# Gated scan layer with a shared expert and top-two routed experts

A Trainium2 kernel in raw Bass, and a series of changes to it. Each change is traced through the code, then its result is given.

The kernel handles eight sequences of 512 tokens, then 43 slots of 256, 128 or 64 routed rows. For each sequence the scalar engine normalises x and writes its F16 high half, the vector engine subtracts that to get the low half, the tensor engine transposes both and projects them in three passes, and the vector engine runs the scan, the top-two choice and the splits of the shared expert's hidden units. Weights of nine sets are loaded to `stage`, scaled by powers of two taken from their sums of squares, and kept in `W` as high and low halves. Rings of four PSUM banks and two or four hidden buffers carry the units between engines. Counting semaphores order the engines; several, such as `ev_act` and `y_ps`, start four above the unit count because of `RING`.

## The inputs

The reference program's inputs, by name, type and shape:

~~~text
L0_attn_x: float32 [8, 512, 256]
L0_attn_Wg: float32 [256, 256]
L0_attn_bg: float32 [256]
L0_attn_Wv: float32 [256, 256]
L0_attn_bv: float32 [256]
L0_attn_Wd: float32 [256, 256]
L0_attn_bd: float32 [256]
L0_ffn_Wg: float32 [8, 256]
L0_ffn_bg: float32 [8]
L0_ffn_bias: float32 [8]
L0_ffn_W1: float32 [8, 1024, 256]
L0_ffn_b1: float32 [8, 1024]
L0_ffn_W2: float32 [8, 256, 1024]
L0_ffn_b2: float32 [8, 256]
L0_ffn_Ws1: float32 [1024, 256]
L0_ffn_bs1: float32 [1024]
L0_ffn_Ws2: float32 [256, 1024]
L0_ffn_bs2: float32 [256]
~~~

## The kernel

This version passes the check below. Parts that the changes do not touch are left out, as marked.

~~~python
from contextlib import ExitStack, contextmanager
import concourse.bass as bass
from concourse import mybir
F32, F16, I32, U32 = mybir.dt.float32, mybir.dt.float16, mybir.dt.int32, mybir.dt.uint32
ALU, ACT, AX = mybir.AluOpType, mybir.ActivationFunctionType, mybir.AxisListType
P = 128
SEQS, SEQ, D, H, E = 8, 512, 256, 1024, 8
TOKENS = SEQS * SEQ
TPB = SEQ // P
KD, KH = D // P, H // P
ROWS, MID, LOW = 256, 128, 64
NA, NB, NC = 28, 8, 7
SLOTS = NA + NB + NC
FIRST = NA // 2
SIZES = (ROWS,) * FIRST + (MID,) + (ROWS, LOW, ROWS, MID) * (NC - 1) + (ROWS, ROWS, LOW, MID)
DEEP = 4
LIST = E * TOKENS + 4 * ROWS
NW = E + 1
HALF = KD * H
WSET = 4 * HALF
GATES = 3 * D
GCOL = GATES + E
XSCALE = 256.0
TOP = 2.0 ** 14
EXPONENT = 0x7F800000
SMALLEST = float(48 << 23)
EPS = 1e-5
SATURATED = 17.5
RING = 4
AHEAD = 3
PROJ = 6
WIDE = 2
WARM = 24
EVENTS = PROJ + KH
EV_A, H_A, S_A = SEQS * EVENTS, SEQS * KH, 2 * SEQS
UNITS = {ROWS: KH, MID: KH // 2, LOW: KH // 2}
COLUMN = {ROWS: 0, MID: NA, LOW: NA + NB}
assert [SIZES.count(r) for r in (ROWS, MID, LOW)] == [NA, NB, NC]
PER = 45
NPAR = 12
SPREAD = {None: (10, 11, 13, 14, 16, 18, 20), SEQS - 2: (9, 10, 11, 12, 13, 14, 15), SEQS - 1: (3, 4, 5, 5, 6, 7, 8)}
FIXED = NA - 1
TAIL = SLOTS - FIXED
FREE = -(-(TOKENS - (E - 1) * (ROWS - 1)) // ROWS)
# ... lines 45 to 51 left out
def ahead(n, c):
    return Slot(n, c, ROWS, n, n * KH, (n - c % DEEP) * 8 + 32, (n - c % 2) * 16 + 32)
def order(n):
    if not 0 <= n < SLOTS:
        return None
    past = SIZES[:n]
    dmas = [16 * max(r // P, 1) for r in SIZES[:n + 1]]
    return Slot(n, n, SIZES[n], past.count(SIZES[n]), sum(UNITS[r] for r in past), sum(dmas[n % DEEP::DEEP]),
                sum(dmas[n % 2::2]))
# ... lines 61 to 67 left out
    def mark(self, ins):
        ins.then_inc(self.sem, 1)
        self.k += 1
# ... lines 71 to 73 left out
    def loop(self, trips, per):
        start = self.k
        assert not self.base
        with self.eng.Fori(0, trips) as i:
            self.base, self.k = i * per + start, 0
            yield i
            assert self.k == per, self.k
        self.base, self.k = 0, start + trips * per
def layer(nc, x, w1, w2, gates, b1, b2, gbias, sbias, out):
    ctx = ExitStack()
    with ctx:
        def sb(name, shape, dt):
            return ctx.enter_context(nc.sbuf_tensor(name, shape, dt))
        def sem(name):
            return ctx.enter_context(nc.semaphore(name))
        xhl_dram = nc.dram_tensor("xhl_rows", (TOKENS + ROWS, 2 * D), F16, kind="Internal").ap()
        list_dram = nc.dram_tensor("lists", (LIST, 2), U32, kind="Internal").ap()
        W = sb("W", [P, NW * WSET], F16)
        PT = sb("PT", [P, NW, NPAR], F32)
# ... lines 93 to 148 left out
        a_gate, a_half = small[:, 72:73], small[:, 73:74]
        b1max, b1red = small[:, 80:89], small[:, 90:99]
        gb, gb2 = small[:, 100:108], small[:, 108:116]
        sbt = small[:, 116:122]
        count = small[:, 124:132]
        count_i, pad_i = small[:, 132:140].bitcast(I32), small[:, 140:148].bitcast(I32)
        pad, pad_end, room = small[:, 148:156], small[:, 156:164], small[:, 164:172]
        twos_i, twos = rt[:, 472:480].bitcast(I32), rt[:, 480:488]
        item_at, item_at_i = rt[:, 488:488 + TAIL], rt[:, 504:504 + TAIL].bitcast(I32)
        rest = arena[:, 7552:7680]
        ones_e, lows_e, mid_end, low_end = rest[:, 0:8], rest[:, 8:16], rest[:, 16:25], rest[:, 25:33]
        step_mid, step_low, both, room_low = rest[:, 33:42], rest[:, 42:50], rest[:, 50:58], rest[:, 58:66]
        ones_i, lows_i = rest[:, 66:74].bitcast(I32), rest[:, 74:82].bitcast(I32)
        item_sets, item_addr, item_used = (late[:, 193 + i * TAIL:193 + (i + 1) * TAIL] for i in range(3))
        scratch = small[:, 172:173]
        carry, ebase = small[:, 176:184], small[:, 184:192]
        one = small[:, 192:200]
        top_z = small[:, 200:208].rearrange("p (k t) -> p k t", k=2)
        top_t = small[:, 208:216]
        best = small[:, 216:220]
        place_f = small[:, 220:228]
        scratch_a, scratch_p = small[:, 228:229], small[:, 230:232]
# ... lines 171 to 186 left out
        bank = [ctx.enter_context(nc.psum_tensor(f"bank{i}", [P, 512], F32)) for i in range(8)]
        ps_e = bank[0:4]
        ps_y = bank[4:6]
        ps_t = bank[6]
        ps_t16 = ps_t[:, :].bitcast(F16)
        ps_low16 = [ps_e[i][:, :].bitcast(F16) for i in (3, 1)]
        ps_l = bank[7]
        x_in = [sem(f"x_in{i}") for i in range(2)]
        w_in = [[sem(f"w_in{l}{part}") for part in range(2)] for l in range(2)]
        gate_in, tab_in, bs2_in = sem("gate_in"), sem("tab_in"), sem("bs2_in")
        xhi_half, ghi_half, set_ok = sem("xhi_half"), sem("ghi_half"), sem("set_ok")
        const_ok = sem("const_ok")
        spare_ok = sem("spare_ok")
        spare_out = sem("spare_out")
        stage_used = [[sem(f"stage_used{l}{part}") for part in range(2)] for l in range(2)]
        gw_ok = sem("gw_ok")
        ssq_ok, norm_ok, scale_ok, whi_ok = sem("ssq_ok"), sem("norm_ok"), sem("scale_ok"), sem("whi_ok")
        var_ok, rs_ok, xs_ok, xhi_ok, xhl_ok = (sem(n) for n in ("var_ok", "rs_ok", "xs_ok", "xhi_ok", "xhl_ok"))
        b1_ok, iota_ok, bias_half = sem("b1_ok"), sem("iota_ok"), sem("bias_half")
        xhl_out = sem("xhl_out")
        xT_ps, xT_ok = sem("xT_ps"), sem("xT_ok")
# ... lines 208 to 236 left out
        def _(sp):
# ... lines 238 to 245 left out
            for l in range(2):
                for part in range(2):
                    load_w(l, part, 0)
            sp.dma_start(PT[:, :, 4:NPAR], b1).then_inc(tab_in, 16)
            sp.dma_start(gb, gbias[0].partition_broadcast(P)).then_inc(tab_in, 16)
            sp.dma_start(gb2, gbias[1].partition_broadcast(P)).then_inc(tab_in, 16)
# ... lines 252 to 261 left out
            def store_xhl(b):
                sp.wait_ge(xhl_ok, b + 1)
                sp.dma_start(xhl_v[b], xhl).then_inc(xhl_out, 16)
            def store_base(b):
                sp.wait_ge(y_ok, 2 * b + 2 + 2)
                sp.dma_start(out_v[b], chunks(acc, TPB)).then_inc(o_out, 16)
            def next_weights(n, l, part):
                sp.wait_ge(stage_used[l][part], n)
                load_w(l, part, n)
# ... lines 271 to 273 left out
            for b in range(SEQS):
                if b:
                    for part in range(2):
                        next_weights(b, 1, part)
                    store_base(b - 1)
                if b + 1 < SEQS:
                    store_xhl(b + 1)
                if b + 2 < SEQS:
                    sp.wait_ge(r_ok, 2 * b + 2)
                    load_x(b + 2)
                if 0 < b < SEQS - 1:
                    for part in range(2):
                        next_weights(b + 1, 0, part)
                if b == SEQS - 1:
                    sp.wait_ge(route_ok, 1)
                    first_at = sp.value_load(slot_at[0:1, 0:1], min_val=0, max_val=LIST - ROWS)
                    for u in range(2):
                        sp.wait_ge(list_out[u], SEQS // 2 * 2 * TPB * 16)
                    sp.wait_ge(spare_out, 64)
                    def set_of(s):
# ... lines 294 to 299 left out
                    def set_values(s):
                        w = set_of(s)
                        sp.dma_start(par[s.c][:, :].unsqueeze(1), PT[:, bass.ds(w, 1), :]).then_inc(par_in[s.c], 16)
                        sp.dma_start(b2rows[s.c][:, :].unsqueeze(1), b2[bass.ds(w, 1), :].partition_broadcast(
                            P)).then_inc(b2_in[s.c], 16)
                    for n in range(DEEP):
                        load_list(order(n), slot_rows, rows_list_in, None if n else first_at)
                    for n in range(2):
                        load_list(order(n), slot_adds, adds_list_in)
                        if n == 0:
                            sp.wait_ge(set_ok, NW - 1)
                        set_values(order(n))
                    store_base(b)
# ... lines 313 to 315 left out
            def values_of(s, s2):
# ... lines 317 to 320 left out
                if s2.n == FREE:
                    sp.wait_ge(set_ok, NW)
                set_values(s2)
            def adds_list(s, s2):
# ... lines 325 to 327 left out
            def low_weights(s, l, used):
                if s.kth == 0:
                    for part in range(2):
                        sp.wait_ge(stage_used[l][part], NW)
                else:
                    sp.wait_ge(y_ps, used.unit + used.units + H_A + RING)
                sp.dma_start((low_w1, low_w2)[l], W[:, bass.ds(set_of(s) * WSET + l * 2 * HALF, 2 * HALF)]).then_inc(
                    (low_w1_in, low_w2_in)[l], 16)
            def mid_weights(s, used):
                if s.kth == 0:
                    sp.wait_ge(r_ok, 2 * SEQS)
                else:
                    sp.wait_ge(ev_ps, used.unit + used.units + EV_A)
                sp.dma_start(mid_w1, W[:, bass.ds(set_of(s) * WSET, 2 * HALF)]).then_inc(mid_w1_in, 16)
            small = [order(n) for n in range(SLOTS) if SIZES[n] < ROWS]
            lows, mids = ([s for s in small if s.rows == r] for r in (LOW, MID))
            for n in range(SLOTS):
                s = order(n)
                if n == FIRST - 4:
                    sp.wait_ge(route_ok, 2)
                if n + 4 < SLOTS:
                    rows_list(s, order(n + 4))
                if n == 0:
                    for l in range(2):
                        for part in range(2):
                            next_weights(NW - 1, l, part)
                if n + 2 < SLOTS:
                    values_of(s, order(n + 2))
                if n == FIRST - 3:
                    mid_weights(mids[0], None)
                for l in range(2):
                    if n == FIRST - 2 + l:
                        low_weights(lows[0], l, None)
                for k in range(1, NC):
                    for l in range(2):
                        if n == lows[k - 1].n + 1 + l:
                            low_weights(lows[k], l, lows[k - 1])
                for k in range(1, NB):
                    if n == mids[k - 1].n + 1:
                        mid_weights(mids[k], mids[k - 1])
                if n + 2 < SLOTS:
                    adds_list(s, order(n + 2))
            sp.wait_ge(o_out, 16 * SEQS)
            for u in range(2):
                sp.wait_ge(add_out[u], order(SLOTS - 1 - u).added)
        @block.gpsimd
        def _(pool):
            own = Tally(pool, pool_own)
            def made(ins):
                own.mark(ins)
            made(pool.memset(neghalf, -0.5))
            made(pool.memset(half, 0.5))
            pool.memset(onesf[:, :], 2.0).then_inc(const_ok, 1)
            made(pool.memset(ident[:, :], 0.0))
            made(pool.memset(identf[:, :], 0.0))
# ... lines 383 to 402 left out
            def scatter(b, c):
# ... lines 404 to 407 left out
                else:
                    pool.wait_ge(ev_act, RING + b * EVENTS + SPREAD.get(b, SPREAD[None])[c - 1])
                pool.indirect_dma_start(
                    list_dram, bass.IndirectOffsetOnAxis(ap=place[u][:, c:c + 1], axis=0),
# ... lines 412 to 477 left out
        def _(act):
            A = nc.scalar.activation
# ... lines 480 to 496 left out
            def x_high(b):
                act.wait_ge(xs_ok, b)
                A(xhl[:, :, 0:D], chunks(xs, TPB), ACT.Copy).then_inc(xhi_ok, 1)
            def x_T(b, u, i):
                act.wait_ge(xT_ps, b * 2 + i + 1)
                A(xT[u][:, 2 * i:2 * i + 2, :], chunks(ps_t16, 2), ACT.Copy).then_inc(xT_ok, 1)
            def score(b):
                act.wait_ge(top_ok, b + 1)
                A(top_t, small[:, 200:208], ACT.Tanh, scale=0.5).then_inc(tanh_ok, 1)
            def projection(b, u, i):
                ch, g = divmod(i, 3)
                act.wait_ge(ev_ps, b * EVENTS + i + 1)
                if g == 0:
                    act.wait_ge(scanT_ps, b * 2 + 2)
                if i == 5:
                    act.wait_ge(scan_ok, b * 2 + 1)
                A((sg[ch], tv[ch], dec)[g], ps_e[(2 * u + i) % RING][:, :], ACT.Tanh,
                  bias=sbt[:, 2 * g + ch:2 * g + ch + 1], scale=(a_half, a_gate, a_half)[g]).then_inc(ev_act, 1)
            def gelu_wide(b, u, i):
                act.wait_ge(ev_ps, b * EVENTS + PROJ + i + 1)
                act.wait_ge(hhl_ok, b * KH + i + 1 + RING - WIDE)
                A(h32w[i % WIDE], ps_e[(2 * u + PROJ + i) % RING][:, :], ACT.Gelu, bias=PT[:, 0, 4 + i:5 + i],
                  scale=PT[:, 0, 0:1]).then_inc(ev_act, 1)
            def gelu(s, i, first=False):
                act.wait_ge(ev_ps, s.unit + i + EV_A + 1)
                act.wait_ge(hhl_ok, H_A + RING if first and i < RING else s.unit + i + H_A + 1)
                k, p, e = i % RING, par[s.c], KH // s.units
                r = s.rows if e > 1 else ROWS
                for jj in range(e):
                    c = slice(jj * r, (jj + 1) * r)
                    ins = A(h32[k][:, c], ps_e[k][:, c], ACT.Gelu, bias=p[:, 4 + e * i + jj:5 + e * i + jj],
                            scale=p[:, 0:1])
                ins.then_inc(ev_act, 1)
            def rows_T(s):
                act.wait_ge(rowsT_ps, s.n + 1)
                A(xgT_flat[s.u][:, 0:4 * s.rows], ps_t16[:, 0:4 * s.rows], ACT.Copy).then_inc(rowsT_ok, 1)
            def decay(b, ch):
                act.wait_ge(ev_act, RING + b * EVENTS + 3 * ch + 3)
                A(dec, dec, ACT.Identity, bias=half[:, 0:1], scale=0.499).then_inc(dec_ok, 1)
            def normed(b, u):
                act.wait_ge(rs_ok, b + 1)
                act.wait_ge(xhl_ok, b)
                for t in range(TPB):
                    ins = A(xs[:, t * D:(t + 1) * D], xt[u][:, t * D:(t + 1) * D], ACT.Identity, bias=shift[:, t:t + 1],
                            scale=rs[:, t:t + 1])
                ins.then_inc(xs_ok, 1)
            def opening():
                for i in range(2):
                    projection(0, 0, i)
                for part in range(2):
                    high_part(0, 0, part)
                projection(0, 0, 2)
                decay(0, 0)
                projection(0, 0, 3)
                projection(0, 0, 4)
                high_part(0, 1, 0)
                projection(0, 0, 5)
                act.wait_ge(spare_out, 64)
                act.wait_ge(set_ok, 1)
                gelu_wide(0, 0, 0)
                high_part(0, 1, 1)
                gelu_wide(0, 0, 1)
                decay(0, 1)
                score(0)
                gelu_wide(0, 0, 2)
                gelu_wide(0, 0, 3)
                normed(1, 1)
                gelu_wide(0, 0, 4)
                act.wait_ge(xhl_out, 16)
                x_high(1)
                for i in range(5, KH):
                    gelu_wide(0, 0, i)
                x_T(1, 1, 0)
            def sequence(b, u, last_=False):
                for i in range(PROJ):
                    projection(b, u, i)
                    if i in (2, 5):
                        decay(b, i // 3)
                    if i == 1:
                        if last_:
                            score(b)
                        squares(b, 0, 0)
                    if i == 4:
                        if not last_:
                            score(b)
                        squares(b, 0, 1)
                if last_:
                    act.wait_ge(xhl_out, 16 * SEQS)
                for i in range(KH):
                    gelu_wide(b, u, i)
                    if i in ((1, 2) if last_ else (0, 1)):
                        squares(b, 1, i - last_)
                    if i == 1 and not last_:
                        normed(b + 1, 1 - u)
                    if i == 2 and not last_:
                        act.wait_ge(xhl_out, b * 16 + 16)
                        x_high(b + 1)
                    if 0 <= i - 3 < 4:
                        high_part(b, (i - 3) // 2, (i - 3) % 2)
                if last_:
                    rows_T(order(0))
                else:
                    for i in range(2):
                        x_T(b + 1, 1 - u, i)
            nc.scalar.preload_act_table(ACT.Gelu)
            act.nop().then_inc(ev_act, RING)
            act.wait_ge(gate_in, 16)
            for part in range(2):
# ... lines 605 to 608 left out
            for t in range(TPB):
                A(xhl[:, t, 0:D], xt[0][:, t * D:(t + 1) * D], ACT.Identity, bias=shift[:, t:t + 1],
                  scale=rs[:, t:t + 1]).then_inc(xhi_half if t < TPB - 1 else xhi_ok, 1)
            act.wait_ge(scale_ok, 1)
            A(gw[:, 0, :, 0:D], chunks(graw, KD)[:, :, 0:D], ACT.Copy, scale=scl[:, 0:1]).then_inc(ghi_half, 1)
            x_T(0, 0, 0)
            A(gw[:, 0, :, D:GCOL], chunks(graw, KD)[:, :, D:GCOL], ACT.Copy, scale=scl[:, 0:1]).then_inc(whi_ok, 1)
            for part in range(4):
                squares(0, part // 2, part % 2)
# ... lines 618 to 623 left out
            def slot(s, turn1=None, turn2=None, first=False, part_of=None):
                act.wait_ge(par_in[s.c], (s.n - s.c) * 4 + 16)
                for j in range(KH):
                    gelu(s, j, first)
                    if part_of is not None and j in (1, 3, 5, 6):
                        part_of(NW - 1, *{1: (0, 0), 3: (0, 1), 5: (1, 0), 6: (1, 1)}[j])
                    if j == 4 and turn1 is not None:
                        rows_T(turn1)
                if turn2 is not None:
                    rows_T(turn2)
# ... lines 634 to 649 left out
        def _(dve):
            own = Tally(dve, dve_own)
            V = nc.vector
# ... lines 653 to 655 left out
            def scales(n):
                dve.wait_ge(norm_ok, 1 if n is None else n + 2)
                sums = ps_y[0][:, 0:4] if n is None or isinstance(n, int) and n == 0 else ps_l[:, 128:132]
                if isinstance(n, int) and n == 0:
                    own.mark(V.tensor_scalar(b1red, ps_y[0][:, 8:8 + NW], 0.5, None, ALU.mult))
                root_i, pw_i, scl_i = root.bitcast(I32), pw[:, 2:3].bitcast(I32), scl.bitcast(I32)
                seq(V.tensor_reduce(total, sums.rearrange("p (l q) -> p l q", q=2), AX.X, ALU.add))
                seq(V.tensor_scalar(total.bitcast(I32), total.bitcast(I32), SMALLEST, 0.5, ALU.max, ALU.mult))
                seq(V.tensor_scalar(root_i, total.bitcast(I32), EXPONENT, None, ALU.bitwise_and))
                V.tensor_scalar(scl_i[:, 0:2], root_i, -1.0, float((268 - 63) << 23), ALU.mult,
                                ALU.add).then_inc(scale_ok, 1)
                if n is None:
                    own.mark(V.tensor_scalar(a_gate, root[:, 0:1], 2.0 ** 63 / (TOP * XSCALE), None, ALU.mult))
                    own.mark(V.tensor_scalar(a_half, root[:, 0:1], 2.0 ** 62 / (TOP * XSCALE), None, ALU.mult))
                    return
                set_ = PT[:, bass.ds(n, 1), :].squeeze(1)
                seq(V.tensor_scalar(bound, root[:, 0:1], 2.0 ** 68, b1red[:, bass.ds(n, 1)], ALU.mult, ALU.add))
                own.mark(V.tensor_scalar(set_[:, 0:1], root[:, 0:1], 2.0 ** 63 / (TOP * XSCALE), None, ALU.mult))
                seq(V.tensor_scalar(pw_i, bound.bitcast(I32), EXPONENT, None, ALU.bitwise_and))
                own.mark(V.tensor_scalar(set_[:, 1:2].bitcast(I32), pw_i, -1.0, float(268 << 23), ALU.mult, ALU.add))
                if isinstance(n, int) and n == NW - 1:
                    own.settle()
                V.tensor_scalar(set_[:, 2:3], root[:, 1:2], 2.0 ** 63 / TOP ** 2, pw[:, 2:3], ALU.mult,
                                ALU.mult).then_inc(set_ok, 1)
            def low_part(n, l, part):
                dve.wait_ge(whi_ok, n * 4 + 2 + 2 * l + part)
                o = n * WSET + l * 2 * HALF + part * HALF // 2
                ins = V.scalar_tensor_tensor(out=W[:, bass.ds(o + HALF, HALF // 2)],
                                             in0=stage[l][:, part * HALF // 2:(part + 1) * HALF // 2],
                                             scalar=scl[:, l:l + 1], in1=W[:, bass.ds(o, HALF // 2)], op0=ALU.mult,
                                             op1=ALU.subtract)
                ins.then_inc(stage_used[l][part], 1)
# ... lines 688 to 710 left out
            def low_turned(b, u):
                dve.wait_ge(xT_ps, 2 * b + 2)
                V.tensor_copy(xT[u][:, 2:4, :], chunks(ps_low16[b], 2)).then_inc(xT_ok, 1)
# ... lines 714 to 717 left out
            def x_low(b):
                dve.wait_ge(xhi_ok, b + 1)
                V.tensor_tensor(xhl[:, :, D:2 * D], chunks(xs, TPB), xhl[:, :, 0:D],
                                ALU.subtract).then_inc(xhl_ok, 1)
            def scan_input(b, ch):
                dve.wait_ge(ev_act, b * EVENTS + 3 * ch + 2 + RING)
                own.mark(V.scalar_tensor_tensor(out=sg[ch], in0=sg[ch], scalar=1.0, in1=tv[ch], op0=ALU.add,
                                                op1=ALU.mult))
            def scan(b, ch):
                own.settle()
                dve.wait_ge(dec_ok, b * 2 + ch + 1)
                V.tensor_tensor_scan(tv[ch], dec, sg[ch], 0.0, ALU.mult, ALU.add).then_inc(scan_ok, 1)
            def residual(b, u, i):
                dve.wait_ge(scanT_ps, b * 2 + i + 1 + 2)
                c = slice(i * 512, (i + 1) * 512)
                V.scalar_tensor_tensor(out=acc[:, c], in0=ps_t[:, :], scalar=0.5, in1=xt[u][:, c], op0=ALU.mult,
                                       op1=ALU.add).then_inc(r_ok, 1)
            def shared_result(b, i):
                dve.wait_ge(y_ps, (b + 1) * KH + RING)
                c = slice(i * 512, (i + 1) * 512)
                V.scalar_tensor_tensor(out=acc[:, c], in0=ps_y[i][:, :], scalar=PT[:, 0, 2:3], in1=acc[:, c],
# ... lines 739 to 765 left out
            def places(b, u):
                dve.wait_ge(rank_ps, b + 1)
                ranks = ps_l[:, 64:96].rearrange("p (t e) -> p t e", e=E)
                seq(V.tensor_tensor(pos, ranks, carry.unsqueeze(1).to_broadcast([P, TPB, E]), ALU.add))
                own.mark(V.tensor_tensor(carry, carry, ps_l[:, 96:104], ALU.add))
                seq(V.tensor_tensor(ohp, oh, pos.unsqueeze(1).to_broadcast([P, 2, TPB, E]), ALU.mult))
                seq(V.tensor_reduce(place_f, ohp, AX.X, ALU.add))
                dve.wait_ge(entry_ok, b * 2 + 2)
                own.mark(V.tensor_copy(place[u][:, :], place_f))
                dve.wait_ge(tanh_ok, b + 1)
                v = entry[u][:, :].bitcast(F32).rearrange("p (n c) -> p n c", c=2)[:, :, 1:2]
                V.tensor_scalar(v, top_t.unsqueeze(2), 0.5, 0.5, ALU.mult, ALU.add).then_inc(place_ok, 1)
            def split(v, hi, lo, p):
                seq(V.tensor_scalar(hi, v, p[:, 1:2], None, ALU.mult))
                V.scalar_tensor_tensor(out=lo, in0=v, scalar=p[:, 1:2], in1=hi, op0=ALU.mult,
                                       op1=ALU.subtract).then_inc(hhl_ok, 1)
            def split_wide(b, i):
                dve.wait_ge(ev_act, b * EVENTS + PROJ + i + 1 + RING)
                dve.wait_ge(y_ps, b * KH + i + 1 + RING - WIDE)
                split(h32w[i % WIDE], hhlw[i % WIDE][:, 0, :], hhlw[i % WIDE][:, 1, :], PT[:, 0, :])
            def split_h(s, i, first=False):
                dve.wait_ge(ev_act, s.unit + i + EV_A + 1 + RING)
                dve.wait_ge(y_ps, H_A + RING if first and i < RING else s.unit + i + H_A + 1)
                k, c = i % RING, slice(0, s.rows * KH // s.units)
                split(h32[k][:, c], hhl[k][:, 0, c], hhl[k][:, 1, c], par[s.c])
            def opening():
                for part in range(4):
                    best_two(0, part)
                scales(0)
                scan_input(0, 0)
                for part in range(2):
                    low_part(0, 0, part)
                scan(0, 0)
                best_two(0, 4)
                low_part(0, 1, 0)
                split_wide(0, 0)
                low_part(0, 1, 1)
                split_wide(0, 1)
                variances(1, 1)
                split_wide(0, 2)
                scan_input(0, 1)
                scan(0, 1)
                split_wide(0, 3)
                places(0, 0)
                split_wide(0, 4)
                dve.wait_ge(bs2_in, 16)
                own.mark(V.tensor_scalar(bs2[:, :], bs2[:, :], 0.5, None, ALU.mult))
                residual(0, 0, 0)
                split_wide(0, 5)
                x_low(1)
                residual(0, 0, 1)
                split_wide(0, 6)
                split_wide(0, 7)
                low_turned(1, 1)
                dve.wait_ge(iota_ok, 1)
                own.mark(V.tensor_copy(starts, starts_i))
                own.mark(V.tensor_copy(item_at, item_at_i))
            def sequence(b, u, last_=False):
                if last_:
                    for part in range(5):
                        best_two(b, part)
                for part in range(2):
                    if not isinstance(b, int) or b > 1:
                        low_part(b - 1, 1, part)
                    if last_ and part == 0:
                        places(b, u)
                if not last_:
                    shared_result(b - 1, 0)
                    shared_result(b - 1, 1)
                    for part in range(5):
                        best_two(b, part)
                scan_input(b, 0)
                scan(b, 0)
                if last_:
                    shared_result(b - 1, 0)
                    shared_result(b - 1, 1)
                scan_input(b, 1)
                if not last_:
                    variances(b + 1, 1 - u)
                for i in range(KH):
                    split_wide(b, i)
                    if i == 0:
                        if not last_:
                            places(b, u)
                        scan(b, 1)
                    if last_ and i in (0, 1):
                        tables(i)
                    if i == (2 if last_ else 1):
                        scales(b)
                    if i == 2:
                        if not last_:
                            x_low(b + 1)
                        dve.wait_ge(o_out, b * 16)
                    if i in (2, 3):
                        residual(b, u, i - 2)
                    if i == 4 and not last_:
                        low_part(b, 0, 0)
                    if last_ and i >= 4:
                        low_part(b, (i - 4) // 2, (i - 4) % 2)
                if not last_:
                    low_part(b, 0, 1)
            def tables(part):
                if part == 0:
                    own.settle()
                    seq(V.tensor_tensor(count, carry, ebase, ALU.subtract))
                    seq(V.tensor_scalar(count_i, count, float(LOW - 1), None, ALU.add))
                    seq(V.tensor_scalar(pad_i, count_i, -LOW, None, ALU.bitwise_and))
                    seq(V.tensor_scalar(twos_i, pad_i, -ROWS, None, ALU.bitwise_and))
                    seq(V.tensor_copy(twos, twos_i))
                    own.mark(V.tensor_tensor_scan(pad_end, one, twos, 0.0, ALU.mult, ALU.add))
# ... lines 876 to 991 left out
            def turn(s):
                dve.wait_ge(y_ps, s.unit + s.units + H_A + RING)
                V.tensor_scalar(yT, ps_y[s.u][:, 0:KD * LOW], par[s.c][:, 2:3], None, ALU.mult).then_inc(yT_ok, 1)
            def bias_rows(s):
# ... lines 996 to 1012 left out
            def result(s):
                if s.rows == LOW:
                    dve.wait_ge(yT_ps, s.kth + 1)
                else:
                    dve.wait_ge(y_ps, s.unit + s.units + H_A + RING)
                own.settle()
                for t in range(s.tiles):
# ... lines 1020 to 1026 left out
            def slot(s, back, late=(), first=False, low=None):
                for j in range(KH):
                    split_h(s, j, first)
                    if j == 0 and back is not None and back.rows == LOW:
                        turn(back)
                    if j == 1 and back is not None and back.rows != LOW:
                        result(back)
                    if j == 2 and back is not None and back.rows == LOW:
                        result(back)
                    if j in late:
                        late_tables(late[j])
                    if j == (6 if low is not None else 5):
                        bias_rows(s)
                    if j == 3 and low is not None:
                        low_part(NW - 1, *low)
            def small_slot(s, back):
                for k in range(s.units):
                    split_h(s, k)
                    if k == 0 and back.rows == LOW:
                        turn(back)
                    if k == 1:
                        result(back)
                    if k == 3:
                        bias_rows(s)
            slot(order(0), None, late={1: 0, 2: 1, 4: 2, 5: 3}, first=True)
            slot(order(1), order(0), late={1: 4, 2: 5, 4: 6, 5: 7})
            slot(order(2), order(1), late={1: 8, 2: 9, 4: 10, 5: 11})
            slot(order(3), order(2), late={1: 12, 2: 13, 4: 14})
            scales(NW - 1)
            for n in range(4, 8):
                slot(order(n), order(n - 1), low=divmod(n - 4, 2))
            with own.loop(1, 4 * (KH + 3)) as it:
                for v in range(4):
                    slot(ahead(it * 4 + 8 + v, v), ahead(it * 4 + 7 + v, 3 + v))
            slot(order(FIRST - 2), order(FIRST - 3))
            slot(order(FIRST - 1), order(FIRST - 2))
            for n in range(FIRST, SLOTS):
                (slot if SIZES[n] == ROWS else small_slot)(order(n), order(n - 1))
            result(order(SLOTS - 1))
        @block.tensor
        def _(pe):
            T = nc.tensor
            PASSES = ((0, 0), (0, 1), (1, 0))
            def x_transposes(b, i, to=ps_t16):
                for q in range(2):
                    for t in range(TPB):
                        c = (2 * i + q) * P
                        ins = T.transpose(to[:, q * SEQ + t * P:q * SEQ + (t + 1) * P], xhl[:, t, c:c + P],
                                          ident[:, :])
                ins.then_inc(xT_ps, 1)
            def norm_sum(n, sums):
                pe.wait_ge(ssq_ok, n + 2)
                T.matmul(sums, onesf[:, :], ssq, start=True, stop=True).then_inc(norm_ok, 1)
            def logits(b, u, first):
                pe.wait_ge(xT_ok, b * 2 + 2)
                if not first:
                    pe.wait_ge(place_ok, b)
                    pe.wait_ge(scale_ok, b + 1)
                for t in range(TPB):
                    for n in range(2 * KD):
                        c, xp = n // 2, n % 2
                        ins = T.matmul(ps_l[:, 2 * t * E:(2 * t + 2 - xp) * E], xT[u][:, 2 * xp + c, t * P:(t + 1) * P],
                                       gw[:, 0:2 - xp, c, GATES:GCOL], start=n == 0, stop=n == 2 * KD - 1,
                                       skip_group_check=True)
                ins.then_inc(logit_ps, 1)
            def ranks(b):
                pe.wait_ge(top_ok, b + 1)
# ... lines 1094 to 1098 left out
            def scan_transposes(b, i):
                for t in range(2 * i, 2 * i + 2):
                    for ch in range(KD):
                        o = (t % 2) * D + ch * P
                        ins = T.transpose(ps_t[:, o:o + P], tv[ch][:, t * P:(t + 1) * P], identf[:, :])
                ins.then_inc(scanT_ps, 1)
            def projection(b, u, i):
                ch, g = divmod(i, 3)
                pe.wait_ge(ev_act, b * EVENTS + i + 1)
                for n in range(3 * KD):
                    c, (xp, wp) = n // 3, PASSES[n % 3]
                    o = g * D + ch * P
                    ins = T.matmul(ps_e[(2 * u + i) % RING][:, :], gw[:, wp, c, o:o + P], xT[u][:, 2 * xp + c, :],
                                   start=n == 0, stop=n == 3 * KD - 1)
                ins.then_inc(ev_ps, 1)
            def weights(w, o, n):
                return W[:, o:o + n] if w is None else W[:, bass.ds(w + o, n)]
            def layer1(ev, bank_, rhs, j, w):
                pe.wait_ge(ev_act, ev + 1)
                for n in range(3 * KD):
                    c, (wp, xp) = n // 3, PASSES[n % 3]
# ... lines 1120 to 1122 left out
            def layer2(h, banks, j, w):
                for t in range(2 * len(banks)):
                    for hp, wp in PASSES:
                        ins = T.matmul(banks[t // 2][:, (t % 2) * D:(t % 2 + 1) * D], h[:, hp, t * P:(t + 1) * P],
                                       weights(w, (2 + wp) * HALF + j * D, D),
                                       start=(j, t % 2, hp, wp) == (0, 0, 0, 0), stop=(j, hp, wp) == (KH - 1, 1, 0),
                                       skip_group_check=True)
                ins.then_inc(y_ps, 1)
            def make(b, u, k):
                if k < PROJ:
# ... lines 1133 to 1152 left out
            def second_layer(s, j, w):
# ... lines 1154 to 1161 left out
                for c in range(KD if s.rows == LOW else 1):
                    for jj in range(2):
                        for hp, wp in PASSES:
# ... lines 1165 to 1170 left out
                            ins = T.matmul(to, left, right, start=(j, c, jj, hp, wp) == (0, 0, 0, 0, 0),
                                           stop=(j, jj, hp, wp) == (s.units - 1, 1, 1, 0), skip_group_check=True)
                ins.then_inc(y_ps, 1)
            def turn_back(s):
                pe.wait_ge(yT_ok, s.kth + 1)
# ... lines 1176 to 1190 left out
            def sequence(b, u, first=False, last_=False):
# ... lines 1192 to 1208 left out
                for i in range(KH):
                    if i + AHEAD < KH:
                        make(b, u, PROJ + i + AHEAD)
                    if i == KH - 1 and last_:
                        pe.wait_ge(route_ok, 1)
                        w = weight_set(order(0))
                        pe.wait_ge(r_ok, b * 2 + 2)
                        row_transposes(order(0))
                    if i == 0:
                        pe.wait_ge(y_ok, b * 2 + 2)
                    if first and i % 4 == 0:
                        pe.wait_ge(stage_used[1][i // 4], 1)
                    pe.wait_ge(hhl_ok, b * KH + i + 1 + RING)
                    layer2(hhlw[i % WIDE], ps_y, i, None)
                    if i == last_ and not first:
                        pe.wait_ge(place_ok, b + 1)
                        norm_sum(b, ps_l[:, 128:132])
                    if i == 1 + 2 * first:
                        pe.wait_ge(scan_ok, b * 2 + 2)
                        scan_transposes(b, 0)
                    if i == 2 + 2 * first:
                        pe.wait_ge(r_ok, b * 2 + 1)
                        scan_transposes(b, 1)
                    if first and i == 6:
                        pe.wait_ge(xhl_ok, 2)
                        pe.wait_ge(r_ok, 2)
                        x_transposes(1, 0)
                        pe.wait_ge(ev_act, RING + EVENTS)
                        x_transposes(1, 1, ps_low16[1])
                    if i == 4 and not first and not last_:
                        pe.wait_ge(xhl_ok, b + 2)
                        pe.wait_ge(r_ok, b * 2 + 2)
                        x_transposes(b + 1, 0)
                    if i == 5 and not first and not last_:
                        pe.wait_ge(xT_ok, b * 2 + 3)
                        x_transposes(b + 1, 1)
                if last_:
                    for part in range(2):
                        pe.wait_ge(stage_used[0][part], NW - 1)
                    pe.wait_ge(rowsT_ok, 1)
                    for j in range(AHEAD):
                        first_layer(order(0), j, w)
                    for part in range(2):
                        pe.wait_ge(stage_used[1][part], NW - 1)
            pe.nop().then_inc(scanT_ps, 2)
            pe.nop().then_inc(y_ps, RING)
            pe.wait_ge(const_ok, 5)
            for i in range(4 * WARM - 8):
                T.matmul(ps_e[2][:, 0:P], ones[:, :], ones[:, :], start=True, stop=True)
            norm_sum(-1, ps_y[0][:, 0:4])
            for i in range(WARM // 2):
                T.matmul(ps_e[2][:, 0:P], ones[:, :], ones[:, :], start=True, stop=True)
            pe.wait_ge(xhi_ok, 1)
            x_transposes(0, 0)
            pe.wait_ge(xhl_ok, 1)
            x_transposes(0, 1, ps_low16[0])
            for i in range(WARM // 2):
# ... lines 1266 to 1269 left out
            sequence(SEQS - 1, 1, last_=True)
            def slot(s, nxt, w, turn1=None, turn2=None, back=None, later=None, ready=None):
                w_next = ready
                for j in range(s.units):
                    i = j + AHEAD
                    if i < s.units:
                        first_layer(s, i, w)
                    elif nxt is not None:
                        if i == s.units:
                            pe.wait_ge(rowsT_ok, nxt.n + 1)
                            if nxt.n == FREE:
                                for l in range(2):
                                    for part in range(2):
                                        pe.wait_ge(stage_used[l][part], NW)
                            if nxt.rows != LOW and ready is None:
                                w_next = weight_set(nxt)
                            if later is not None:
                                w_later = weight_set(later)
                        first_layer(nxt, i - s.units, w_next)
                    second_layer(s, j, w)
                    if j == (1 if s.rows == ROWS else 0) and back is not None:
                        turn_back(back)
                    if j == 2 and turn1 is not None:
                        row_transposes(turn1)
                    if (s.n, j) == (2, 4):
                        norm_sum(NW - 1, ps_l[:, 128:132])
                    if j == (4 if s.rows == ROWS else 0) and turn2 is not None:
                        row_transposes(turn2)
                return w_later if later is not None else w_next
# ... lines 1299 to 1312 left out
def kernel(**inputs):
# ... lines 1314 to 1330 left out
    aps = [nc.dram_tensor(k, v.shape, mybir.dt.from_np(v.dtype), kind="ExternalInput").ap() for k, v in arrays.items()]
    out = nc.dram_tensor("out", (TOKENS + ROWS, D), F32, kind="ExternalOutput").ap()
# ... lines 1333 to 1336 left out
~~~

## The check

Each version is built for the chip and then run in the instruction-level simulator with its race detector on. The run must end, and the outputs must be finite and agree with the reference within bounds. A version can fail by a data race (a PSUM bank conflict among them), a semaphore race, a deadlock, NaN or inf, wrong values, a read of memory that it has not written, or a refusal by the build. The simulator fills memory that was never written with NaN and refuses most reads of bytes that still belong to an earlier tile.

## Change 1, to the kernel above

~~~diff
--- before.py
+++ after.py
@@ -155,10 +155,9 @@
         pad, pad_end, room = small[:, 148:156], small[:, 156:164], small[:, 164:172]
         twos_i, twos = rt[:, 472:480].bitcast(I32), rt[:, 480:488]
         item_at, item_at_i = rt[:, 488:488 + TAIL], rt[:, 504:504 + TAIL].bitcast(I32)
-        rest = arena[:, 7552:7680]
-        ones_e, lows_e, mid_end, low_end = rest[:, 0:8], rest[:, 8:16], rest[:, 16:25], rest[:, 25:33]
-        step_mid, step_low, both, room_low = rest[:, 33:42], rest[:, 42:50], rest[:, 50:58], rest[:, 58:66]
-        ones_i, lows_i = rest[:, 66:74].bitcast(I32), rest[:, 74:82].bitcast(I32)
+        ones_e, lows_e, mid_end, low_end = onesf[:, 0:8], onesf[:, 8:16], onesf[:, 16:25], onesf[:, 25:33]
+        step_mid, step_low, both, room_low = onesf[:, 33:42], onesf[:, 42:50], onesf[:, 50:58], onesf[:, 58:66]
+        ones_i, lows_i = onesf[:, 66:74].bitcast(I32), onesf[:, 74:82].bitcast(I32)
         item_sets, item_addr, item_used = (late[:, 193 + i * TAIL:193 + (i + 1) * TAIL] for i in range(3))
         scratch = small[:, 172:173]
         carry, ebase = small[:, 176:184], small[:, 184:192]
@@ -281,7 +280,7 @@
                 if b + 2 < SEQS:
                     sp.wait_ge(r_ok, 2 * b + 2)
                     load_x(b + 2)
-                if 0 < b < SEQS - 1:
+                if b:
                     for part in range(2):
                         next_weights(b + 1, 0, part)
                 if b == SEQS - 1:
@@ -347,10 +346,6 @@
                     sp.wait_ge(route_ok, 2)
                 if n + 4 < SLOTS:
                     rows_list(s, order(n + 4))
-                if n == 0:
-                    for l in range(2):
-                        for part in range(2):
-                            next_weights(NW - 1, l, part)
                 if n + 2 < SLOTS:
                     values_of(s, order(n + 2))
                 if n == FIRST - 3:
@@ -367,6 +362,9 @@
                         mid_weights(mids[k], mids[k - 1])
                 if n + 2 < SLOTS:
                     adds_list(s, order(n + 2))
+                if n == 0:
+                    for part in range(2):
+                        next_weights(NW - 1, 1, part)
             sp.wait_ge(o_out, 16 * SEQS)
             for u in range(2):
                 sp.wait_ge(add_out[u], order(SLOTS - 1 - u).added)
@@ -812,10 +810,10 @@
                 own.mark(V.tensor_scalar(bs2[:, :], bs2[:, :], 0.5, None, ALU.mult))
                 residual(0, 0, 0)
                 split_wide(0, 5)
-                x_low(1)
                 residual(0, 0, 1)
                 split_wide(0, 6)
                 split_wide(0, 7)
+                x_low(1)
                 low_turned(1, 1)
                 dve.wait_ge(iota_ok, 1)
                 own.mark(V.tensor_copy(starts, starts_i))
@@ -1035,7 +1033,7 @@
                         result(back)
                     if j in late:
                         late_tables(late[j])
-                    if j == (6 if low is not None else 5):
+                    if j == 5:
                         bias_rows(s)
                     if j == 3 and low is not None:
                         low_part(NW - 1, *low)
@@ -1229,12 +1227,10 @@
                     if i == 2 + 2 * first:
                         pe.wait_ge(r_ok, b * 2 + 1)
                         scan_transposes(b, 1)
-                    if first and i == 6:
-                        pe.wait_ge(xhl_ok, 2)
-                        pe.wait_ge(r_ok, 2)
-                        x_transposes(1, 0)
-                        pe.wait_ge(ev_act, RING + EVENTS)
-                        x_transposes(1, 1, ps_low16[1])
+                    if first and i >= 6:
+                        pe.wait_ge(*((xhi_ok, 2), (xhl_ok, 2))[i - 6])
+                        pe.wait_ge(*((r_ok, 2), (ev_act, RING + EVENTS))[i - 6])
+                        x_transposes(1, i - 6, (ps_t16, ps_low16[1])[i - 6])
                     if i == 4 and not first and not last_:
                         pe.wait_ge(xhl_ok, b + 2)
                         pe.wait_ge(r_ok, b * 2 + 2)
~~~

The change places the table views in onesf instead of arena, moves the last set's weight loads in the sync queue, and moves x_low(1), bias_rows and the sequence-1 x_transposes. Two things are to be checked: whether x_transposes(1, 0) reads only the half of xhl that xhi_ok covers, and whether every norm_sum that reads onesf has finished before the table code writes into its columns.

`x_transposes(1, 0)` takes `c = (2 * i + q) * P`, so columns 0 to 255 of `xhl`. `x_high(1)` writes exactly `xhl[:, :, 0:D]` and brings `xhi_ok` to 2, after the prologue's one increment. The other half is transposed at `i == 7`, behind `(xhl_ok, 2)`. This place holds.

`onesf` is set to 2.0 once, by `pool.memset`. In `norm_sum` it is the stationary operand, so its column m weights the total of partition m. Set 8's sum is issued at `(s.n, j) == (2, 4)`. By then the tensor engine has consumed the hidden units of slots 0 and 1, whose `split_h` calls share the vector queue with `late_tables` 0 to 7. Columns 0 to 81 are now table storage, and no printed line restores 2.0.

`scales(NW - 1)` gets wrong totals in those partitions. Where a column reads as almost 0, as a small integer's bits do in F32, the total is raised to `SMALLEST`; exponent 48 halves to 24 and `scl` becomes 2^54. `stage` times that overflows F16, and set 8's part of `W` is non-finite.

Verdict: it produces NaN or inf.

Result: the version produced NaN or inf.

~~~text
NonfiniteError: W has 26624 nonfinite elements, 20.3125%
~~~

## Change 2, to the kernel above

~~~diff
--- before.py
+++ after.py
@@ -195,6 +195,7 @@
         w_in = [[sem(f"w_in{l}{part}") for part in range(2)] for l in range(2)]
         gate_in, tab_in, bs2_in = sem("gate_in"), sem("tab_in"), sem("bs2_in")
         xhi_half, ghi_half, set_ok = sem("xhi_half"), sem("ghi_half"), sem("set_ok")
+        hhi_ok = sem("hhi_ok")
         const_ok = sem("const_ok")
         spare_ok = sem("spare_ok")
         spare_out = sem("spare_out")
@@ -540,6 +541,9 @@
                     ins = A(xs[:, t * D:(t + 1) * D], xt[u][:, t * D:(t + 1) * D], ACT.Identity, bias=shift[:, t:t + 1],
                             scale=rs[:, t:t + 1])
                 ins.then_inc(xs_ok, 1)
+            def high_half(i):
+                act.wait_ge(y_ps, i + 1 + RING - WIDE)
+                A(hhlw[i % WIDE][:, 0, :], h32w[i % WIDE], ACT.Copy, scale=PT[:, 0, 1:2]).then_inc(hhi_ok, 1)
             def opening():
                 for i in range(2):
                     projection(0, 0, i)
@@ -560,12 +564,14 @@
                 score(0)
                 gelu_wide(0, 0, 2)
                 gelu_wide(0, 0, 3)
+                high_half(3)
                 normed(1, 1)
                 gelu_wide(0, 0, 4)
                 act.wait_ge(xhl_out, 16)
                 x_high(1)
                 for i in range(5, KH):
                     gelu_wide(0, 0, i)
+                    high_half(i)
                 x_T(1, 1, 0)
             def sequence(b, u, last_=False):
                 for i in range(PROJ):
@@ -783,6 +789,10 @@
                 dve.wait_ge(ev_act, b * EVENTS + PROJ + i + 1 + RING)
                 dve.wait_ge(y_ps, b * KH + i + 1 + RING - WIDE)
                 split(h32w[i % WIDE], hhlw[i % WIDE][:, 0, :], hhlw[i % WIDE][:, 1, :], PT[:, 0, :])
+            def low_half(i, made):
+                dve.wait_ge(hhi_ok, made)
+                V.scalar_tensor_tensor(out=hhlw[i % WIDE][:, 1, :], in0=h32w[i % WIDE], scalar=PT[:, 0, 1:2],
+                                       in1=hhlw[i % WIDE][:, 0, :], op0=ALU.mult, op1=ALU.subtract).then_inc(hhl_ok, 1)
             def split_h(s, i, first=False):
                 dve.wait_ge(ev_act, s.unit + i + EV_A + 1 + RING)
                 dve.wait_ge(y_ps, H_A + RING if first and i < RING else s.unit + i + H_A + 1)
@@ -805,17 +815,17 @@
                 split_wide(0, 2)
                 scan_input(0, 1)
                 scan(0, 1)
-                split_wide(0, 3)
+                low_half(3, 1)
                 places(0, 0)
                 split_wide(0, 4)
                 dve.wait_ge(bs2_in, 16)
                 own.mark(V.tensor_scalar(bs2[:, :], bs2[:, :], 0.5, None, ALU.mult))
                 residual(0, 0, 0)
-                split_wide(0, 5)
+                low_half(5, 2)
                 x_low(1)
                 residual(0, 0, 1)
-                split_wide(0, 6)
-                split_wide(0, 7)
+                low_half(6, 3)
+                low_half(7, 4)
                 low_turned(1, 1)
                 dve.wait_ge(iota_ok, 1)
                 own.mark(V.tensor_copy(starts, starts_i))
~~~

The change moves the high-half scaling of opening units 3, 5, 6 and 7 to the scalar engine as high_half, and leaves the vector engine low_half, gated by hhi_ok. Two things are to be checked: whether gelu_wide's write of h32w[i % WIDE] is complete when high_half reads it, and whether gelu_wide overwrites an h32w buffer only after low_half has read it.

`gelu_wide(0, 0, 3)` writes `h32w[1]`, and `high_half(3)`, next on the same queue, reads it. `high_half(3)` waits only for `y_ps` at 3 + 1 + 4 - 2 = 6, which is `RING` plus `layer2` of units 0 and 1. The `hhl_ok` wait before it, also 6, covers the splits of units 0 and 1. The last `ev_act` count awaited on this queue is 10, in `decay(0, 1)`, and that is the six projections. Unit 3 finishes at count 14; `split_wide` waits for it, `high_half` does not.

For reuse, `gelu_wide(0, 0, 5)` waits for `hhl_ok` at 8, four splits above `RING`, so `low_half(3, 1)` has read `h32w[1]` by then. The second place holds.

The first does not. The Trainium skill's page "ScalarE: Activation LUTs" states that back-to-back ACTIVATEs overlap, and "VectorE: DVE Perf Modes" reports stale reads when an engine consumes its own result without a semaphore. The read in `high_half(3)` races with the write in `gelu_wide(0, 0, 3)`.

Verdict: it fails with a data race.

Result: the version failed with a data race.

~~~text
RaceCondition: Single-core race (core 0)
READ(arena) without proper synchronization with prior op WRITE(arena) which is Activation instruction #32, but this READ is only synchronized with Activation instructions through #28.
Prior Instruction I-3874 : ACT Activation wait:S[hhl_ok]>=6 out=[dt.float32@arena_set+512:[[7680, 128], [1, 512]]] in=[dt.float32@bank1_set:[[512, 128], [1, 512]], dt.float32@PT_set+7:[[108, 128], [1, 1]], dt.float32@PT_set:[[108, 128], [1, 1]], 0] func=ActivationFunctionType.Gelu  update:S[ev_act]++1
Current Instruction I-3876 : ACT Activation wait:S[y_ps]>=6 out=[dt.float16@arena_set+3072:[[15360, 128], [1, 512]]] in=[dt.float32@arena_set+512:[[7680, 128], [1, 512]], 0, dt.float32@PT_set+1:[[108, 128], [1, 1]], 0] func=ActivationFunctionType.Copy  update:S[hhi_ok]++1
~~~

## Change 3, to the kernel above

~~~diff
--- before.py
+++ after.py
@@ -195,6 +195,7 @@
         w_in = [[sem(f"w_in{l}{part}") for part in range(2)] for l in range(2)]
         gate_in, tab_in, bs2_in = sem("gate_in"), sem("tab_in"), sem("bs2_in")
         xhi_half, ghi_half, set_ok = sem("xhi_half"), sem("ghi_half"), sem("set_ok")
+        hhi_ok = sem("hhi_ok")
         const_ok = sem("const_ok")
         spare_ok = sem("spare_ok")
         spare_out = sem("spare_out")
@@ -540,6 +541,10 @@
                     ins = A(xs[:, t * D:(t + 1) * D], xt[u][:, t * D:(t + 1) * D], ACT.Identity, bias=shift[:, t:t + 1],
                             scale=rs[:, t:t + 1])
                 ins.then_inc(xs_ok, 1)
+            def high_half(i):
+                act.wait_ge(ev_act, PROJ + i + 1 + RING)
+                act.wait_ge(y_ps, i + 1 + RING - WIDE)
+                A(hhlw[i % WIDE][:, 0, :], h32w[i % WIDE], ACT.Copy, scale=PT[:, 0, 1:2]).then_inc(hhi_ok, 1)
             def opening():
                 for i in range(2):
                     projection(0, 0, i)
@@ -560,12 +565,14 @@
                 score(0)
                 gelu_wide(0, 0, 2)
                 gelu_wide(0, 0, 3)
+                high_half(3)
                 normed(1, 1)
                 gelu_wide(0, 0, 4)
                 act.wait_ge(xhl_out, 16)
                 x_high(1)
                 for i in range(5, KH):
                     gelu_wide(0, 0, i)
+                    high_half(i)
                 x_T(1, 1, 0)
             def sequence(b, u, last_=False):
                 for i in range(PROJ):
@@ -783,6 +790,10 @@
                 dve.wait_ge(ev_act, b * EVENTS + PROJ + i + 1 + RING)
                 dve.wait_ge(y_ps, b * KH + i + 1 + RING - WIDE)
                 split(h32w[i % WIDE], hhlw[i % WIDE][:, 0, :], hhlw[i % WIDE][:, 1, :], PT[:, 0, :])
+            def low_half(i, made):
+                dve.wait_ge(hhi_ok, made)
+                V.scalar_tensor_tensor(out=hhlw[i % WIDE][:, 1, :], in0=h32w[i % WIDE], scalar=PT[:, 0, 1:2],
+                                       in1=hhlw[i % WIDE][:, 0, :], op0=ALU.mult, op1=ALU.subtract).then_inc(hhl_ok, 1)
             def split_h(s, i, first=False):
                 dve.wait_ge(ev_act, s.unit + i + EV_A + 1 + RING)
                 dve.wait_ge(y_ps, H_A + RING if first and i < RING else s.unit + i + H_A + 1)
@@ -805,18 +816,21 @@
                 split_wide(0, 2)
                 scan_input(0, 1)
                 scan(0, 1)
-                split_wide(0, 3)
+                low_half(3, 1)
                 places(0, 0)
                 split_wide(0, 4)
                 dve.wait_ge(bs2_in, 16)
                 own.mark(V.tensor_scalar(bs2[:, :], bs2[:, :], 0.5, None, ALU.mult))
                 residual(0, 0, 0)
                 split_wide(0, 5)
-                x_low(1)
+                scales(1)
                 residual(0, 0, 1)
                 split_wide(0, 6)
                 split_wide(0, 7)
+                x_low(1)
                 low_turned(1, 1)
+                for part in range(2):
+                    low_part(1, 0, part)
                 dve.wait_ge(iota_ok, 1)
                 own.mark(V.tensor_copy(starts, starts_i))
                 own.mark(V.tensor_copy(item_at, item_at_i))
@@ -825,8 +839,7 @@
                     for part in range(5):
                         best_two(b, part)
                 for part in range(2):
-                    if not isinstance(b, int) or b > 1:
-                        low_part(b - 1, 1, part)
+                    low_part(b, 1, part)
                     if last_ and part == 0:
                         places(b, u)
                 if not last_:
@@ -851,7 +864,7 @@
                     if last_ and i in (0, 1):
                         tables(i)
                     if i == (2 if last_ else 1):
-                        scales(b)
+                        scales(b + 1)
                     if i == 2:
                         if not last_:
                             x_low(b + 1)
@@ -859,11 +872,11 @@
                     if i in (2, 3):
                         residual(b, u, i - 2)
                     if i == 4 and not last_:
-                        low_part(b, 0, 0)
+                        low_part(b + 1, 0, 0)
                     if last_ and i >= 4:
-                        low_part(b, (i - 4) // 2, (i - 4) % 2)
+                        low_part(b + 1, (i - 4) // 2, (i - 4) % 2)
                 if not last_:
-                    low_part(b, 0, 1)
+                    low_part(b + 1, 0, 1)
             def tables(part):
                 if part == 0:
                     own.settle()
~~~

The change adds high_half on the scalar engine, uses low_half for opening unit 3, and advances the vector engine's scales and low_part calls by one weight set. Two things are to be checked: whether hhlw[i % WIDE][:, 0, :] is written in order with its readers for units 5 to 7, and whether norm_ok can reach the count for which scales(1) waits in the opening.

For unit 5 the scalar engine's `high_half(5)` waits for `ev_act` at 16 and `y_ps` at 8, then writes `hhlw[1][:, 0, :]`. The vector engine still runs `split_wide(0, 5)`, which waits for the same 16 and 8 and whose first `tensor_scalar` writes the same half. `low_half` replaces the split for unit 3 only. `split_wide` never waits for `hhi_ok`, and `high_half(5)` waits for nothing that this split raises. Two engines are released by the same counts, and their writes of `hhlw[1][:, 0, :]` are a data race. Units 6 and 7 repeat the pattern.

`scales(1)` waits for `norm_ok` at 3, the sums for -1, 0 and 1. `norm_sum(1)` stands in the tensor engine's sequence 1. To get there, that engine must pass `hhl_ok` at 6 + 1 + 4 = 11 in sequence 0, which needs `split_wide(0, 6)`, queued behind `scales(1)`. That is a deadlock as well.

The race is met first, because `split_wide(0, 5)` stands in front of `scales(1)` on the vector queue.

Verdict: it fails with a data race.

Result: the version failed with a data race.

~~~text
RaceCondition: Single-core race (core 0)
WRITE(arena) without proper synchronization with prior op WRITE(arena) which is Activation instruction #41, but this WRITE is only synchronized with Activation instructions through #40.
Prior Instruction I-3895 : ACT Activation wait:S[y_ps]>=8 out=[dt.float16@arena_set+3072:[[15360, 128], [1, 512]]] in=[dt.float32@arena_set+512:[[7680, 128], [1, 512]], 0, dt.float32@PT_set+1:[[108, 128], [1, 1]], 0] func=ActivationFunctionType.Copy  update:S[hhi_ok]++1
[cut]
~~~

## Change 4, to the kernel above

~~~diff
--- before.py
+++ after.py
@@ -195,6 +195,7 @@
         w_in = [[sem(f"w_in{l}{part}") for part in range(2)] for l in range(2)]
         gate_in, tab_in, bs2_in = sem("gate_in"), sem("tab_in"), sem("bs2_in")
         xhi_half, ghi_half, set_ok = sem("xhi_half"), sem("ghi_half"), sem("set_ok")
+        hhi_ok = sem("hhi_ok")
         const_ok = sem("const_ok")
         spare_ok = sem("spare_ok")
         spare_out = sem("spare_out")
@@ -540,6 +541,10 @@
                     ins = A(xs[:, t * D:(t + 1) * D], xt[u][:, t * D:(t + 1) * D], ACT.Identity, bias=shift[:, t:t + 1],
                             scale=rs[:, t:t + 1])
                 ins.then_inc(xs_ok, 1)
+            def high_half(i):
+                act.wait_ge(ev_act, PROJ + i + 1 + RING)
+                act.wait_ge(y_ps, i + 1 + RING - WIDE)
+                A(hhlw[i % WIDE][:, 0, :], h32w[i % WIDE], ACT.Copy, scale=PT[:, 0, 1:2]).then_inc(hhi_ok, 1)
             def opening():
                 for i in range(2):
                     projection(0, 0, i)
@@ -560,12 +565,14 @@
                 score(0)
                 gelu_wide(0, 0, 2)
                 gelu_wide(0, 0, 3)
+                high_half(3)
                 normed(1, 1)
                 gelu_wide(0, 0, 4)
                 act.wait_ge(xhl_out, 16)
                 x_high(1)
                 for i in range(5, KH):
                     gelu_wide(0, 0, i)
+                    high_half(i)
                 x_T(1, 1, 0)
             def sequence(b, u, last_=False):
                 for i in range(PROJ):
@@ -783,6 +790,10 @@
                 dve.wait_ge(ev_act, b * EVENTS + PROJ + i + 1 + RING)
                 dve.wait_ge(y_ps, b * KH + i + 1 + RING - WIDE)
                 split(h32w[i % WIDE], hhlw[i % WIDE][:, 0, :], hhlw[i % WIDE][:, 1, :], PT[:, 0, :])
+            def low_half(i, made):
+                dve.wait_ge(hhi_ok, made)
+                V.scalar_tensor_tensor(out=hhlw[i % WIDE][:, 1, :], in0=h32w[i % WIDE], scalar=PT[:, 0, 1:2],
+                                       in1=hhlw[i % WIDE][:, 0, :], op0=ALU.mult, op1=ALU.subtract).then_inc(hhl_ok, 1)
             def split_h(s, i, first=False):
                 dve.wait_ge(ev_act, s.unit + i + EV_A + 1 + RING)
                 dve.wait_ge(y_ps, H_A + RING if first and i < RING else s.unit + i + H_A + 1)
@@ -805,17 +816,17 @@
                 split_wide(0, 2)
                 scan_input(0, 1)
                 scan(0, 1)
-                split_wide(0, 3)
+                low_half(3, 1)
                 places(0, 0)
                 split_wide(0, 4)
                 dve.wait_ge(bs2_in, 16)
                 own.mark(V.tensor_scalar(bs2[:, :], bs2[:, :], 0.5, None, ALU.mult))
                 residual(0, 0, 0)
-                split_wide(0, 5)
+                low_half(5, 2)
                 x_low(1)
                 residual(0, 0, 1)
-                split_wide(0, 6)
-                split_wide(0, 7)
+                low_half(6, 3)
+                low_half(7, 4)
                 low_turned(1, 1)
                 dve.wait_ge(iota_ok, 1)
                 own.mark(V.tensor_copy(starts, starts_i))
~~~

The change moves the high-half scaling of opening units 3, 5, 6 and 7 to the scalar engine as high_half, which waits on ev_act and y_ps, and leaves low_half to the vector engine. Two things are to be checked: whether the ev_act count in high_half covers gelu_wide's write of h32w[i % WIDE], and whether the waits on y_ps, hhi_ok and hhl_ok can all be met.

`ev_act` receives 4 from `act.nop()`, then one per projection and one per Gelu unit. When `high_half(3)` waits, its queue has issued 4 + 6 + 4 = 14 increments, and it waits for 6 + 3 + 1 + 4 = 14. For units 5, 6 and 7 the figures are 16, 17 and 18 on both sides. Each count therefore needs the completion of that unit's own `gelu_wide`, and `h32w[i % WIDE]` is complete when read.

`y_ps` at i + 3 is `RING` plus `layer2` of units 0 to i - 2, so the old contents of `hhlw[i % WIDE]` have been consumed. `high_half(3)` needs units 0 and 1, which use plain splits. `high_half(5)` needs unit 3, so `low_half(3, 1)`, so `high_half(3)`, earlier on its queue. `high_half(6)` needs unit 4, a plain split, and `high_half(7)` needs unit 5, released by `high_half(5)`.

`hhi_ok` rises 1 to 4 in the order of the `low_half` calls. Each of those adds one to `hhl_ok` in place of the split, so the tensor engine's waits up to 12 are met, and every chain leads backwards.

Verdict: it passes the check.

Result: the version passed the check.

## Change 5, to the kernel above

~~~diff
--- before.py
+++ after.py
@@ -1035,10 +1035,8 @@
                         result(back)
                     if j in late:
                         late_tables(late[j])
-                    if j == (6 if low is not None else 5):
+                    if j == 5:
                         bias_rows(s)
-                    if j == 3 and low is not None:
-                        low_part(NW - 1, *low)
             def small_slot(s, back):
                 for k in range(s.units):
                     split_h(s, k)
@@ -1052,12 +1050,9 @@
             slot(order(1), order(0), late={1: 4, 2: 5, 4: 6, 5: 7})
             slot(order(2), order(1), late={1: 8, 2: 9, 4: 10, 5: 11})
             slot(order(3), order(2), late={1: 12, 2: 13, 4: 14})
-            scales(NW - 1)
-            for n in range(4, 8):
-                slot(order(n), order(n - 1), low=divmod(n - 4, 2))
-            with own.loop(1, 4 * (KH + 3)) as it:
+            with own.loop(2, 4 * (KH + 3)) as it:
                 for v in range(4):
-                    slot(ahead(it * 4 + 8 + v, v), ahead(it * 4 + 7 + v, 3 + v))
+                    slot(ahead(it * 4 + 4 + v, v), ahead(it * 4 + 3 + v, 3 + v))
             slot(order(FIRST - 2), order(FIRST - 3))
             slot(order(FIRST - 1), order(FIRST - 2))
             for n in range(FIRST, SLOTS):
@@ -1081,7 +1076,7 @@
                 pe.wait_ge(xT_ok, b * 2 + 2)
                 if not first:
                     pe.wait_ge(place_ok, b)
-                    pe.wait_ge(scale_ok, b + 1)
+                    pe.wait_ge(scale_ok, b + 2)
                 for t in range(TPB):
                     for n in range(2 * KD):
                         c, xp = n // 2, n % 2
@@ -1220,9 +1215,9 @@
                         pe.wait_ge(stage_used[1][i // 4], 1)
                     pe.wait_ge(hhl_ok, b * KH + i + 1 + RING)
                     layer2(hhlw[i % WIDE], ps_y, i, None)
-                    if i == last_ and not first:
+                    if i == (4 if first else last_):
                         pe.wait_ge(place_ok, b + 1)
-                        norm_sum(b, ps_l[:, 128:132])
+                        norm_sum(b + 1, ps_l[:, 128:132])
                     if i == 1 + 2 * first:
                         pe.wait_ge(scan_ok, b * 2 + 2)
                         scan_transposes(b, 0)
~~~

The change removes scales(NW - 1) and its low_part calls from the vector engine's slots, runs slots 4 to 11 in a two-trip loop, and advances the tensor engine's norm_sum and scale_ok indices by one. Two things are to be checked: whether scale_ok can reach b + 2 before logits(b) runs, and whether stage_used and set_ok reach the NW counts that later slots await.

`logits(1)` now waits for `scale_ok` at 3. `scales(None)` and `scales(0)` give 2; `scales(1)` follows `places(1, 1)` on the vector queue, which waits for `rank_ps` at 2. `ranks(1)` waits for `top_ok` at 2, the choice made from the output of `logits(1)`. The count cannot come in time.

`set_ok` and `stage_used` keep the increments of sets 0 to 7, which is 8, against waits for `NW` = 9 at slot `FREE` = 10. These are unreachable too.

Both lie behind a third place. In sequence 0, `i == 4`, the tensor engine issues `norm_sum(1, ...)`, which waits for `ssq_ok` at 3. The counts are the gates, set 0 and set 1, and `squares(1, ...)` stands in the scalar engine's sequence 1. That engine must first pass `x_T(1, 1, 0)`, waiting for `xT_ps` at 3. This comes from `x_transposes(1, 0)` at `i == 6`, behind the parked `norm_sum`. The circle is closed. `logits(1)` needs `xT_ok` at 4, after those same transposes, so this deadlock is met first.

Verdict: it deadlocks.

Result: the version deadlocked.

~~~text
DeadlockException: Deadlock detected!
simulate(): machine quiescent with 42 timeline(s) still parked — deadlock:
  core 0 I-2870: parked on SemWait { wait: SyncWait { sync_type: semaphore, id: 145, ant_name: Some("ev_act"), wait_mode: sem_ge_imm, wait_value: Some(20), wait_reg: None }, receive_overhead_ns: 8 }
  core 0 I-3897: parked on SemWait { wait: SyncWait { sync_type: semaphore, id: 133, ant_name: Some("xT_ps"), wait_mode: sem_ge_imm, wait_value: Some(3), wait_reg: None }, receive_overhead_ns: 8 }
  core 0 I-3899: parked on DeviceAcquire { device: Engine { engine: Activation, component: WAIT_STAGE }, role: OTHER, parts: DeviceParts { mask: 65535, mode: 0 } }
[cut]
~~~
